# A change to a kernel

A Trainium2 kernel in raw Bass. Each change is traced through the code before it is run; then its result is given, and at the end why.

## The kernel

This version passes the check below. Parts that the changes do not touch are left out, as marked.

~~~python
from contextlib import ExitStack
import concourse.bass as bass
from concourse import mybir
P = 128
NT = 8
T = P * NT
D = 256
DC = D // P
LN_EPS = 1e-5
MAGIC = 12582912.0
F32 = mybir.dt.float32
BF16 = mybir.dt.bfloat16
I32 = mybir.dt.int32
U8 = mybir.dt.uint8
# ... lines 15 to 21 left out
        self.eng, self.sem, self.n = eng, sem, 0
# ... lines 23 to 27 left out
    def step(self, ins):
        self.mark(ins)
        self.wait()
def build(nc, A, out):
    ctx = ExitStack()
    sems = {}
    def sem(name):
        if name not in sems:
            sems[name] = ctx.enter_context(nc.semaphore(name))
        return sems[name]
    def sb(name, shape, dt=F32):
        return ctx.enter_context(nc.sbuf_tensor(name, shape, dt))
    with ctx:
        psum = ctx.enter_context(nc.psum_tensor("psum", [P, 8 * 512], F32))
        bank = [psum[:, i * 512:(i + 1) * 512] for i in range(8)]
        x = sb("x", [P, NT, D])
        xn = sb("xn", [P, NT, D])
        xnT = sb("xnT", [P, DC, T])
        ctok = sb("ctok", [P, NT, D])
        cT = sb("cT", [P, DC, T])
        ident = sb("ident", [P, P])
        identb = sb("identb", [P, P], BF16)
# ... lines 50 to 63 left out
            def f32(self, *shape):
                n = 1
                for s in shape:
                    n *= s
                v = self.buf[:, self.at:self.at + n]
                self.at += n
                assert self.at <= self.size, self.at
                return shaped(v, shape)
            def bf16(self, *shape):
                n = 1
                for s in shape:
                    n *= s
                words = (n + 1) // 2
                v = self.buf[:, self.at:self.at + words].bitcast(BF16)
                self.at += words
                assert self.at <= self.size, self.at
                return shaped(v, shape)
# ... lines 81 to 86 left out
        def bcast(ap, axis, n):
            dims = [list(d) for d in ap.ap]
            dims.insert(axis, [0, n])
            return bass.AP(tensor=ap.tensor, offset=ap.offset, ap=dims)
        def ln_vector(dve, seq, k):
# ... lines 92 to 99 left out
            nc.vector.tensor_scalar(var_eps[:], mv[:, :, 1], LN_EPS, None, ALU.add).then_inc(sem("var_ready"), 1)
            dve.wait_ge(sem("std_ready"), k + 1)
            seq.step(nc.vector.reciprocal(rstd[:], std[:]))
            seq.step(nc.vector.tensor_tensor(newt[:], rstd[:], rstd[:], ALU.mult))
            seq.step(nc.vector.tensor_tensor(newt[:], newt[:], var_eps[:], ALU.mult))
            seq.step(nc.vector.tensor_scalar(newt[:], newt[:], -0.5, 1.5, ALU.mult, ALU.add))
            seq.step(nc.vector.tensor_tensor(rstd[:], rstd[:], newt[:], ALU.mult))
            for t in range(NT):
                nc.vector.tensor_scalar(xn[:, t, :], x[:, t, :], mv[:, t, 0:1], rstd[:, t:t + 1],
                                        ALU.subtract, ALU.mult).then_inc(sem("xn_ready"), 1)
# ... lines 110 to 116 left out
        def evacuate_T(act, dst, blocks, ready, k):
            for half in range(2):
                for c in range(DC):
                    act.wait_ge(blocks, 4 * k + 2 * half + c + 1)
                    nc.scalar.copy(dst[:, c, half * 512:(half + 1) * 512], bank[2 * half + c][:]).then_inc(ready, 1)
# ... lines 122 to 134 left out
        cTr = r.f32(DC, T)
# ... lines 136 to 139 left out
        z = r.f32(DC, T)
# ... lines 141 to 151 left out
        def l0x_scalar(act):
# ... lines 153 to 157 left out
            for half in range(2):
                for c in range(DC):
                    act.wait_ge(sem("cTr_blocks"), 2 * half + c + 1)
                    nc.scalar.copy(cTr[:, c, half * 512:(half + 1) * 512], bank[4 + 2 * half + c]).then_inc(sem("cTr_ready"), 1)
            ln_scalar(act, 0)
        def l0x_gpsimd(pool):
            nc.gpsimd.memset(ident[:], 0.0).then_inc(sem("pool_consts"), 1)
            nc.gpsimd.memset(identb[:], 0.0).then_inc(sem("pool_consts"), 1)
# ... lines 166 to 171 left out
            nc.gpsimd.affine_select(out=identb[:], in_=identb[:], compare_op=ALU.not_equal, fill=1.0, base=0,
# ... lines 173 to 178 left out
            nc.gpsimd.tensor_tensor(kpad[:, P:P + 1], kpad[:, P:P + 1], dcol[:], ALU.add).then_inc(sem("kpad_ready"), 2)
            pool.wait_ge(sem("cTr_ready"), 4)
            for h in range(H0):
                if h >= KVS:
                    pool.wait_ge(sem("conv_done"), h - KVS + 1)
                for c in range(DC):
                    rows = cTr[:, c, :].rearrange("p (b s) -> p b s", b=NT)[:, :, h * HD0:(h + 1) * HD0]
                    nc.gpsimd.tensor_tensor(kv[:, h % KVS, c, :].rearrange("p (b j i) -> p b j i", b=NT, j=HD0),
                                            bcast(rows, 3, HD0), bcast(rows, 2, HD0),
# ... lines 188 to 216 left out
        def l0x_vector(dve, seq):
            ln_vector(dve, seq, 0)
            dve.wait_ge(sem("xnT_ready"), 4)
            for h in range(H0):
# ... lines 221 to 224 left out
                for c in range(DC):
                    q = xnT[:, c, :].rearrange("p (b s) -> p b s", b=NT)[:, :, h * HD0:(h + 1) * HD0]
                    nc.vector.tensor_tensor(prod[:, s, c, :].rearrange("p (b j i) -> p b j i", b=NT, j=HD0),
                                            bank[2 * s + c][:].rearrange("p (b j i) -> p b j i", b=NT, j=HD0),
                                            bcast(q, 2, HD0), ALU.mult).then_inc(sem("prod_ready"), 1)
                dve.wait_ge(sem("prod_ready"), DC * (h + 1))
                nc.vector.tensor_reduce(
                    z.rearrange("p c (b s) -> p (c b) s", b=NT)[:, :, h * HD0:(h + 1) * HD0],
                    prod[:, s].rearrange("p c (b j i) -> p (c b) j i", b=NT, j=HD0),
                    AX.X, ALU.add).then_inc(sem("z_ready"), 1)
            dve.wait_ge(sem("tg_ready"), 1)
            for t in range(0, NT, 2):
                dve.wait_ge(sem("conv_out"), t + 2)
                seq.mark(nc.vector.scalar_tensor_tensor(x[:, t:t + 2, :].rearrange("p a d -> p (a d)"),
                                                        bank[4 + t // 2][:], tg[:, 0:1],
                                                        x[:, t:t + 2, :].rearrange("p a d -> p (a d)"),
                                                        ALU.mult, ALU.add))
            seq.wait()
        class Moe:
            BIG = 8192.0
            def __init__(self, name, E, K, C, gate, rows_buf, r, stores, earlier=None):
# ... lines 246 to 251 left out
                self.x_dram = nc.dram_tensor(f"{name}_x_dram", [self.slots + K * T, D], F32)
# ... lines 253 to 273 left out
            def sem(self, what):
                return sem(f"moe_{what}")
# ... lines 276 to 282 left out
            def clear_rows(self, sp):
                sp.wait_ge(sem("zeros_ready"), 1)
                sp.dma_start(self.x_dram[0:self.slots, :].rearrange("(g p) d -> p g d", p=P),
                             bcast(zeros[:], 1, self.blocks)).then_inc(self.sem("cleared"), 16)
            def constants(self, pool):
                nc.gpsimd.iota(self.code_base[:], pattern=[[-self.C, self.E]], base=int(self.BIG), channel_multiplier=0,
                               allow_small_or_imprecise_dtypes=True).then_inc(self.sem("consts"), 1)
                nc.gpsimd.iota(self.spare[:], pattern=[[P, NT], [T, self.K]], base=self.slots, channel_multiplier=1,
                               allow_small_or_imprecise_dtypes=True).then_inc(self.sem("consts"), 1)
            def positions_tensor(self, pe, ps):
# ... lines 293 to 297 left out
                for j in range(NT - 1):
                    last = nc.tensor.matmul(ps[:, (j + 1) * E:NT * E], onesb[:], bcast(self.selb[:, j, :], 1, NT - 1 - j),
                                            start=False, stop=(j == NT - 2), skip_group_check=True)
                last.then_inc(self.sem("pos_ready"), 1)
            def slots_vector(self, dve, seq, ps):
# ... lines 303 to 307 left out
                seq.step(nc.vector.scalar_tensor_tensor(self.code, pos, -1.0, bcast(self.code_base[:], 1, NT), ALU.mult, ALU.add))
# ... lines 309 to 315 left out
                seq.step(nc.vector.tensor_scalar(self.slot, self.kcode, -1.0, self.BIG, ALU.mult, ALU.add))
                seq.step(nc.vector.tensor_tensor(self.idx_f, self.slot, self.spare[:], ALU.subtract))
                seq.step(nc.vector.tensor_tensor(self.idx_f, self.idx_f, self.kept, ALU.mult))
                nc.vector.tensor_tensor(self.idx_to[:], self.idx_f, self.spare[:], ALU.add).then_inc(self.sem("idx_ready"), 1)
                nc.vector.tensor_tensor(self.idx_from[:], self.slot, self.kept, ALU.mult).then_inc(self.sem("idx_ready"), 1)
                seq.step(nc.vector.tensor_tensor(self.match, bcast(self.code, 2, K), bcast(self.kcode, 3, E), ALU.is_equal))
                seq.step(nc.vector.tensor_tensor(self.match, self.match, bcast(self.wkeep, 2, K), ALU.mult))
                seq.step(nc.vector.tensor_reduce(self.kweight, self.match, AX.X, ALU.add))
# ... lines 324 to 349 left out
            def rows_scalar(self, act):
                n = 0
                for g0 in range(0, self.blocks, 4):
                    for c in range(DC):
                        self.wait(act, "rowsT_blocks", n + 1)
                        w = min(4, self.blocks - g0) * P
                        nc.scalar.copy(self.rowsT[:, c, g0 * P:g0 * P + w], bank[2 + n % 2][:, 0:w]).then_inc(self.sem("rowsT_ready"), 1)
# ... lines 357 to 370 left out
            def combine_vector(self, dve):
                n = 0
                for t in range(NT):
                    for k in range(self.K):
# ... lines 375 to 377 left out
                        nc.vector.scalar_tensor_tensor(x[:, t, :], self.gathered[:, n % 8, :], self.kweight[:, t, k:k + 1],
                                                       x[:, t, :], ALU.mult, ALU.add).then_inc(self.sem("added"), 1)
                        n += 1
                self.wait(dve, "added", n)
        class Dense:
# ... lines 383 to 385 left out
            def sem(self, what):
                return sem(f"dense_{what}")
# ... lines 388 to 429 left out
            def vector(self, dve, seq):
# ... lines 431 to 438 left out
                def down(m):
                    for v in range(4 * m, 4 * m + 4):
# ... lines 441 to 444 left out
                        if self.scale is None:
                            nc.vector.scalar_tensor_tensor(x[:, t:t + 2, :].rearrange("p a d -> p (a d)"), bank[4 + v % 4][:],
                                                           tg[:, self.gate:self.gate + 1],
                                                           x[:, t:t + 2, :].rearrange("p a d -> p (a d)"),
                                                           ALU.mult, ALU.add).then_inc(self.sem("x_added"), 1)
                        else:
                            for i in range(2):
                                ins = nc.vector.scalar_tensor_tensor(x[:, t + i, :], bank[4 + v % 4][:, i * D:(i + 1) * D],
                                                                     self.scale(m, t + i), x[:, t + i, :], ALU.mult, ALU.add)
# ... lines 454 to 464 left out
        before = sb("before", [P, P], BF16)
# ... lines 466 to 484 left out
        sh_hid = r.f32(2, T)
# ... lines 486 to 553 left out
        def l0f_scalar(act):
# ... lines 555 to 559 left out
            with act.Fori(0, E0 // RING0) as it:
                for s in range(RING0 + 1):
# ... lines 562 to 567 left out
                    if s:
                        act.wait_ge(sem("w0_used"), e)
                        nc.scalar.copy(y0[0:C0, bass.ds(e - 1, 1), :].rearrange("p o d -> p (o d)"), bank[2 + (s - 1) % 2][0:C0, 0:D])\
# ... lines 571 to 574 left out
        def l0f_vector(dve, seq):
# ... lines 576 to 580 left out
            seq.step(nc.vector.tensor_tensor(biased, scores0, bcast(ebias[:], 1, NT), ALU.add))
# ... lines 582 to 587 left out
            seq.mark(nc.vector.tensor_tensor(top, hi1, hi2, ALU.max))
            seq.mark(nc.vector.tensor_tensor(mid, hi1, hi2, ALU.min))
            seq.step(nc.vector.tensor_tensor(low, lo1, lo2, ALU.max))
            seq.step(nc.vector.tensor_tensor(second, mid, low, ALU.max))
            seq.step(nc.vector.tensor_tensor(gval[:, :, 0:NG0], top.rearrange("p (t g) -> p t g", t=NT),
                                             second.rearrange("p (t g) -> p t g", t=NT), ALU.add))
            top_mask(seq, gval, gtop, grep, NG0, TOPG, gmask)
            seq.step(nc.vector.tensor_tensor(mval[:, :, 0:E0].rearrange("p t (g m) -> p t g m", m=GE),
                                             biased.rearrange("p t (g m) -> p t g m", m=GE), bcast(gmask, 3, GE), ALU.mult))
            seq.step(nc.vector.tensor_scalar(mval[:, :, 0:E0], mval[:, :, 0:E0], 0.0, None, ALU.add))
            top_mask(seq, mval, mtop, mrep, E0, K0, moe0.sel)
            nc.vector.tensor_copy(moe0.selb, moe0.sel).then_inc(moe0.sem("sel_ready"), 1)
            seq.step(nc.vector.tensor_tensor(moe0.weight, moe0.sel, scores0, ALU.mult))
            seq.step(nc.vector.tensor_reduce(wsum, moe0.weight, AX.X, ALU.add))
            seq.step(nc.vector.tensor_scalar(wsum, wsum, 1e-20, None, ALU.add))
            seq.step(nc.vector.reciprocal(wsum, wsum))
            seq.step(nc.vector.scalar_tensor_tensor(moe0.weight, moe0.weight, 2.5, bcast(wsum, 2, E0), ALU.mult, ALU.mult))
            moe0.slots_vector(dve, seq, bank[5])
            shared0.vector(dve, seq)
            with dve.Fori(0, E0 // RING0) as it:
                for s in range(RING0):
                    e = it * RING0 + s
                    dve.wait_ge(sem("silu0_done"), e + 1)
                    if s >= 2:
                        dve.wait_ge(sem("w0_used"), e - 1)
                    nc.vector.tensor_tensor(exp_h[:, s % 2, :], exp_s[:, s % 2, :], bank[s % 2][:, 64:64 + C0], ALU.mult)\
                      .then_inc(sem("h0_ready"), 1)
            moe0.combine_vector(dve)
        def top_mask(seq, val, top8, rep, n, k, mask):
            for t in range(NT):
                seq.mark(nc.vector.max(top8[:, t, :], val[:, t, 0:n]))
            seq.wait()
            seq.step(nc.vector.memset(top8[:, :, k:8], NONE))
            for t in range(NT):
                seq.mark(nc.vector.match_replace(rep[:, t, :], top8[:, t, :], val[:, t, :], TAKEN))
            seq.wait()
            seq.step(nc.vector.tensor_scalar(mask, rep[:, :, 0:n], TAKEN, None, ALU.is_equal))
        H2, HD2 = 16, 16
        ROWS = 64
        LN255 = 5.541263545158426
        wq2 = sb("wq2", [P, DC, D])
        wkv2 = sb("wkv2", [P, DC, 2 * D])
        wp2 = sb("wp2", [P, DC, D])
        bqk2 = sb("bqk2", [P, 2, D])
        bv2 = sb("bv2", [P, DC])
        bp2 = sb("bp2", [1, D])
        ones_row = sb("ones_row", [1, P])
        r = Region(arena, ARENA)
        qT2 = r.bf16(H2 // 2, T)
        kT2 = r.bf16(H2 // 2, T)
        v2 = r.bf16(NT, D)
        vT2 = r.f32(DC, T)
        sv2 = r.f32(DC)
        isv2 = r.f32(DC)
        am2 = r.f32(2, NT * H2)
        s2 = r.f32(2, NT * H2)
        is2 = r.f32(2, NT * H2)
        zs2 = r.f32(H2, NT)
        rz2 = r.f32(H2, NT)
        nmax2 = r.f32(H2 * NT)
        bias2 = r.f32(H2 * NT)
        overlay = r.at
        qf2 = r.f32(NT, D)
        kf2 = r.f32(NT, D)
        tmp2 = xn[:]
        qa2 = r.bf16(NT, H2, ROWS)
        ka2 = r.bf16(NT, H2, ROWS)
# ... lines 655 to 667 stand in the diff
                             (wp2[:], A["l1_wp"].rearrange("(c p) n -> p c n", p=P)),
                             (bqk2[:, 0, :], A["l1_bq"].rearrange("(o n) -> o n", o=1).to_broadcast([P, D])),
                             (bqk2[:, 1, :], A["l1_bkv"][0:D].rearrange("(o n) -> o n", o=1).to_broadcast([P, D])),
                             (bv2[:], A["l1_bv"]),
                             (bp2[:], A["l1_bp"].rearrange("(o n) -> o n", o=1))):
                sp.dma_start(dst, src).then_inc(sem("l1x_loaded"), 16)
        L1X_LOADS = 16 * 7
        def l1x_gpsimd(pool):
            nc.gpsimd.memset(ones_row[:], 1.0).then_inc(sem("ones_row_ready"), 1)
        def l1x_tensor(pe):
            ln_tensor(pe, 2)
            pe.wait_ge(sem("xnT_ready"), 12)
            pe.wait_ge(sem("l1x_loaded"), L1X_LOADS)
            for j, (src, w) in enumerate(((xnT, wq2[:, :, :]), (cT, wkv2[:, :, 0:D]))):
                for t in range(NT):
                    for c in range(DC):
                        last = nc.tensor.matmul(bank[4 * j + t // 2][:, t % 2 * D:(t % 2 + 1) * D], src[:, c, t * P:(t + 1) * P],
                                                w[:, c, :], start=(c == 0), stop=(c == DC - 1))
                    if t % 2:
                        last.then_inc(sem("qk2_done"), 1)
            pe.wait_ge(sem("qkf2_ready"), 4)
            for f in range(DC):
                for half in range(2):
                    for c in range(DC):
                        last = nc.tensor.matmul(bank[2 * f + half], wkv2[:, c, D + f * P:D + (f + 1) * P],
                                                cT[:, c, half * 512:(half + 1) * 512], start=(c == 0), stop=(c == DC - 1))
                    last.then_inc(sem("v2_done"), 1)
            for n in range(H2):
                src = qa2 if n < H2 // 2 else ka2
                if n == 0:
                    pe.wait_ge(sem("qkf2_ready"), 8)
                if n % (H2 // 2) == 0:
                    pe.wait_ge(sem("qa2_ready"), 3) if n == 0 else pe.wait_ge(sem("ka2_ready"), 4)
                if n >= 4:
                    pe.wait_ge(sem("qkT2_ready"), n - 3)
                for t in range(NT):
                    last = nc.tensor.transpose(bf(4 + n % 4)[:, t * P:(t + 1) * P],
                                               src[:, t, 2 * (n % 8):2 * (n % 8) + 2, :].rearrange("p a b -> p (a b)"), identb[:])
                last.then_inc(sem("qkT2_blocks"), 1)
            pe.wait_ge(sem("vi2_ready"), 1)
            for t in range(NT):
                for c in range(DC):
                    last = nc.tensor.transpose(bf(t // 4)[:, (t % 4 * DC + c) * P:(t % 4 * DC + c + 1) * P],
                                               vi2[:, c, t * P:(t + 1) * P], identb[:])
                if t % 4 == 3:
                    last.then_inc(sem("v2_blocks"), 1)
            pe.wait_ge(sem("v2_ready"), 2)
            pe.wait_ge(sem("qkT2_ready"), H2)
            def scores(n):
                h, t = n // NT, n % NT
                lo = ROWS * (h % 2)
                if n >= 2:
                    pe.wait_ge(sem("e2_ready"), n - 1)
                for half in range(2):
                    last = nc.tensor.matmul(bank[2 * (n % 2) + half], qT2[lo:lo + 3 * HD2, h // 2, t * P:(t + 1) * P],
                                            kT2[lo:lo + 3 * HD2, h // 2, half * 512:(half + 1) * 512], start=True, stop=True)
# ... lines 724 to 752 stand in the diff
            for t in range(NT):
                ps = bank[4 + t // 2][:, t % 2 * D:(t % 2 + 1) * D]
                nc.tensor.matmul(ps, ones_row[:], bp2[:], start=True, stop=False)
                for c in range(DC):
                    last = nc.tensor.matmul(ps, oT2[:, c, t * P:(t + 1) * P], wp2[:, c, :], start=False, stop=(c == DC - 1))
                if t % 2:
                    last.then_inc(sem("proj2_done"), 1)
        def l1x_scalar(act):
            ln_scalar(act, 2)
            act.wait_ge(sem("l1x_loaded"), L1X_LOADS)
            for f in range(DC):
                for half in range(2):
                    act.wait_ge(sem("v2_done"), 2 * f + half + 1)
                    nc.scalar.activation(vT2[:, f, half * 512:(half + 1) * 512], bank[2 * f + half], ACT.Identity,
                                         bias=bv2[:, f:f + 1]).then_inc(sem("vf2_ready"), 1)
            act.wait_ge(sem("kd2_ready"), 1)
            kd = kf2.rearrange("p t (h d) -> p (t h) d", h=H2)
            ka = ka2.rearrange("p t h r -> p (t h) r")
            nc.scalar.copy(ka[:, :, 0:HD2], kd).then_inc(sem("ka2_high"), 1)
            act.wait_ge(sem("kd2_ready"), 2)
            nc.scalar.copy(ka[:, :, HD2:2 * HD2], tmp2.rearrange("p t (h d) -> p (t h) d", h=H2)).then_inc(sem("ka2_high"), 1)
            for n in range(H2):
                act.wait_ge(sem("qkT2_blocks"), n + 1)
                dst = (qT2 if n < H2 // 2 else kT2)[:, n % 8, :]
                nc.scalar.copy(dst, bf(4 + n % 4)).then_inc(sem("qkT2_ready"), 1)
# ... lines 778 to 798 stand in the diff
                    nc.scalar.activation(oT2[:, c, half * 512:(half + 1) * 512], bank[2 * half + c], ACT.Copy,
                                         scale=sv2[:, c:c + 1]).then_inc(sem("oT2_ready"), 1)
        def l1x_vector(dve, seq):
            ln_vector(dve, seq, 2)
            dve.wait_ge(sem("l1x_loaded"), L1X_LOADS)
            seq.mark(nc.vector.memset(qa2, 0.0))
            seq.mark(nc.vector.memset(ka2, 0.0))
            for j, dst in enumerate((qf2, kf2)):
                for b in range(4):
                    dve.wait_ge(sem("qk2_done"), 4 * j + b + 1)
                    nc.vector.tensor_tensor(dst[:, 2 * b:2 * b + 2, :], bank[4 * j + b].rearrange("p (a d) -> p a d", a=2),
                                            bcast(bqk2[:, j, :], 1, 2), ALU.add).then_inc(sem("qkf2_ready"), 1)
            dve.wait_ge(sem("qkf2_ready"), 8)
            for j, src in enumerate((qf2, kf2)):
                seq.mark(nc.vector.tensor_reduce(am2[:, j, :], src.rearrange("p t (h d) -> p (t h) d", h=H2), AX.X, ALU.max,
                                                 apply_absolute_value=True))
            seq.wait()
            for j, by in enumerate((HD2 ** -0.5 / 127.0, 1.0 / 127.0)):
                seq.mark(nc.vector.tensor_scalar(s2[:, j, :], am2[:, j, :], by, 1e-8, ALU.mult, ALU.max))
            seq.wait()
            seq.step(nc.vector.reciprocal(is2[:].rearrange("p j n -> p (j n)"), s2[:].rearrange("p j n -> p (j n)")))
            seq.step(nc.vector.tensor_scalar(is2[:, 0, :], is2[:, 0, :], HD2 ** -0.5, None, ALU.mult))
            def integers(j, src):
                v3 = src.rearrange("p t (h d) -> p (t h) d", h=H2)
                flat = src.rearrange("p t d -> p (t d)")
                seq.step(nc.vector.tensor_tensor(v3, v3, bcast(is2[:, j, :], 2, HD2), ALU.mult))
                seq.step(nc.vector.tensor_scalar(flat, flat, 127.0, -127.0, ALU.min, ALU.max))
                seq.step(nc.vector.tensor_scalar(flat, flat, MAGIC, MAGIC, ALU.add, ALU.subtract))
            integers(0, qf2)
            qa = qa2.rearrange("p t h r -> p (t h) r")
            nc.vector.tensor_copy(qa[:, :, 0:3 * HD2].rearrange("p n (a d) -> p n a d", a=3),
                                  bcast(qf2.rearrange("p t (h d) -> p (t h) d", h=H2), 2, 3)).then_inc(sem("qa2_ready"), 3)
            integers(1, kf2)
            k3 = kf2.rearrange("p t (h d) -> p (t h) d", h=H2)
            t3 = tmp2.rearrange("p t (h d) -> p (t h) d", h=H2)
            ka = ka2.rearrange("p t h r -> p (t h) r")
            nc.vector.tensor_tensor(k3, k3, bcast(s2[:, 1, :], 2, HD2), ALU.mult).then_inc(sem("kd2_ready"), 1)
            dve.wait_ge(sem("ka2_high"), 1)
            nc.vector.tensor_tensor(t3, k3, ka[:, :, 0:HD2], ALU.subtract).then_inc(sem("kd2_ready"), 1)
            dve.wait_ge(sem("ka2_high"), 2)
            dve.wait_ge(sem("kd2_ready"), 2)
            nc.vector.tensor_tensor(ka[:, :, 2 * HD2:3 * HD2], t3, ka[:, :, HD2:2 * HD2], ALU.subtract).then_inc(sem("ka2_ready"), 4)
            dve.wait_ge(sem("vf2_ready"), 4)
            seq.step(nc.vector.tensor_reduce(sv2, vT2, AX.X, ALU.max, apply_absolute_value=True))
            seq.step(nc.vector.tensor_scalar(sv2, sv2, 1.0 / 127.0, 1e-8, ALU.mult, ALU.max))
            seq.step(nc.vector.reciprocal(isv2, sv2))
            for c in range(DC):
                seq.mark(nc.vector.tensor_scalar(vT2[:, c, :], vT2[:, c, :], isv2[:, c:c + 1], 127.0, ALU.mult, ALU.min))
            seq.wait()
            seq.step(nc.vector.tensor_scalar(vT2, vT2, -127.0, MAGIC, ALU.max, ALU.add))
            dve.wait_ge(sem("qa2_ready"), 3)
            nc.vector.tensor_scalar(vi2, vT2, MAGIC, None, ALU.subtract).then_inc(sem("vi2_ready"), 1)
            for b in range(2):
                dve.wait_ge(sem("v2_blocks"), b + 1)
                nc.vector.tensor_copy(v2[:, 4 * b:4 * b + 4, :].rearrange("p t d -> p (t d)"), bf(b)).then_inc(sem("v2_ready"), 1)
            def top(n):
                h, t = n // NT, n % NT
                dve.wait_ge(sem("scores2_done"), n + 1)
                seq.step(nc.vector.tensor_reduce(nmax2[:, n:n + 1], psum[:, n % 2 * T:(n % 2 + 1) * T], AX.X, ALU.max, negate=True))
                nc.vector.tensor_scalar(bias2[:, n:n + 1], nmax2[:, n:n + 1], s2[:, 0, t * H2 + h:t * H2 + h + 1], LN255,
# ... lines 859 to 873 stand in the diff
            for n in range(U + 1):
                if n < U:
# ... lines 876 to 884 stand in the diff
                                                        tg[:, 1:2], x[:, 2 * b:2 * b + 2, :].rearrange("p a d -> p (a d)"),
                                                        ALU.mult, ALU.add))
            seq.wait()
        def small_softmax_vector(dve, seq, n, E, ps, shifted, probs, mx, total):
            dve.wait_ge(sem("router_logits"), n)
            lg = ps[:, 0:NT * E].rearrange("p (t e) -> p t e", t=NT)
            seq.step(nc.vector.tensor_reduce(mx, lg, AX.X, ALU.max))
            nc.vector.tensor_tensor(shifted, lg, bcast(mx, 2, E), ALU.subtract).then_inc(sem("router_shifted"), 1)
            dve.wait_ge(sem("router_exp"), n)
            seq.step(nc.vector.tensor_reduce(total, probs, AX.X, ALU.add))
            seq.step(nc.vector.reciprocal(total, total))
            seq.step(nc.vector.tensor_tensor(probs, probs, bcast(total, 2, E), ALU.mult))
        def small_softmax_scalar(act, n, shifted, probs):
            act.wait_ge(sem("router_shifted"), n)
            nc.scalar.activation(probs, shifted, ACT.Exp).then_inc(sem("router_exp"), 1)
        def router_tensor(pe, E, w, ps):
            for t in range(NT):
                for c in range(DC):
                    last = nc.tensor.matmul(ps[:, t * E:(t + 1) * E], xnT[:, c, t * P:(t + 1) * P], w[:, c, :],
                                            start=(c == 0), stop=(c == DC - 1))
            last.then_inc(sem("router_logits"), 1)
        E3, N3 = 16, 18
        rw3 = sb("rw3", [P, DC, E3])
        rbias3 = sb("rbias3", [P, E3])
        r = Region(arena, ARENA)
        probs3 = r.f32(NT, E3)
        shifted3 = r.f32(NT, E3)
        mx3 = r.f32(NT)
        total3 = r.f32(NT)
        val3 = r.f32(NT, E3 + 8)
        top3 = r.f32(NT, 8)
        rep3 = r.f32(NT, E3 + 8)
        mix3 = r.f32(NT, E3)
        hid3 = r.f32(2, T)
        scr3 = r.f32(2, 512)
        W3 = 10 * 1024 // 768
        w3_at = [(RING0 + s) % W3 for s in range(W3)]
        def w3(m):
            a = w3_at[m % W3] * 768
            return wring[:, a:a + 768]
        def loaded3(pe, m):
            slot = w3_at[m % W3]
            pe.wait_ge(sem(f"ring_loaded{slot}"), 16 * (m // W3 + 1 + (E0 // RING0 if slot < RING0 else 0)))
        def scale3(m, t):
            return mix3[:, t, m:m + 1] if m < E3 else tg[:, 5:6]
        dense3 = Dense("dense3", N3, 5, w3, loaded3, hid3, scr3, scale=scale3, earlier=2)
        def l1f_sync(sp):
            sp.dma_start(rw3[:], A["l1_router"].rearrange("(c p) e -> p c e", p=P)).then_inc(sem("l1f_small_loaded"), 16)
            sp.dma_start(rbias3[:], A["l1_rbias"].rearrange("(o n) -> o n", o=1).to_broadcast([P, E3])).then_inc(sem("l1f_small_loaded"), 16)
        def l1f_sync2(sp):
            for m in range(N3):
                if m == W3 - RING0:
                    sp.wait_ge(sem("w0_used"), E0)
                if m >= W3:
                    dense3.wait(sp, "down_done", 4 * (m - W3) + 4)
                sp.dma_start(w3(m), A["l1_experts"][m]).then_inc(sem(f"ring_loaded{w3_at[m % W3]}"), 16)
        def l1f_tensor(pe):
            ln_tensor(pe, 3)
            pe.wait_ge(sem("xnT_ready"), 16)
            pe.wait_ge(sem("l1f_small_loaded"), 32)
            router_tensor(pe, E3, rw3, bank[6])
            dense3.tensor(pe)
        def l1f_scalar(act):
            ln_scalar(act, 3)
            small_softmax_scalar(act, 1, shifted3, probs3)
            dense3.scalar(act)
        def l1f_vector(dve, seq):
# ... lines 952 to 955 left out
            seq.step(nc.vector.tensor_tensor(val3[:, :, 0:E3], bank[6][:, 0:NT * E3].rearrange("p (t e) -> p t e", t=NT),
                                             bcast(rbias3[:], 1, NT), ALU.add))
            top_mask(seq, val3, top3, rep3, E3, 2, mix3)
            seq.step(nc.vector.tensor_tensor(mix3, mix3, probs3, ALU.mult))
            seq.step(nc.vector.tensor_reduce(total3, mix3, AX.X, ALU.add))
            seq.step(nc.vector.reciprocal(total3, total3))
            seq.step(nc.vector.scalar_tensor_tensor(mix3, mix3, tg[:, 5:6], bcast(total3, 2, E3), ALU.mult, ALU.mult))
# ... lines 963 to 970 left out
        mask4 = r.f32(NT, P)
        mask6u = r.f32(NT * P // 4).bitcast(U8)
        mask6 = r.f32(NT, P)
# ... lines 974 to 977 left out
        qT4 = r.f32(DC, T)
        kT4 = r.f32(DC, T)
# ... lines 980 to 987 left out
        class Attention:
            def __init__(self, name, gate, q, k, v, earlier):
                self.name, self.gate, self.q, self.k, self.v, self.earlier = name, gate, q, k, v, earlier
            def sem(self, what):
                return sem(f"attn_{what}")
# ... lines 993 to 1011 left out
            def scalar(self, act):
                for b in range(NT):
                    self.wait(act, "nmax_ready", b // 4 + 1)
                    nc.scalar.activation(p4[:, b, :], s4[:, b, :], ACT.Exp, bias=nmax4[:, b:b + 1],
                                         accum_out=sum4[:, b:b + 1]).then_inc(self.sem("p_ready"), 1)
                for i in range(2):
                    self.wait(act, "p_blocks", i + 1)
                    nc.scalar.copy(pT4[:, 4 * i:4 * i + 4, :].rearrange("p b q -> p (b q)"), bank[6 + i]).then_inc(self.sem("pT_ready"), 1)
            def vector(self, dve, seq, mask, offset=None, valid=None):
                for i in range(2):
                    four = slice(4 * i, 4 * i + 4)
                    self.wait(dve, "scores_done", i + 1)
                    seq.step(nc.vector.scalar_tensor_tensor(s4[:, four, :], bank[4 + i].rearrange("p (b k) -> p b k", b=4), D ** -0.5,
                                                            mask[:, four, :], ALU.mult, ALU.add if offset is None else ALU.mult))
                    if offset is not None:
                        seq.step(nc.vector.tensor_tensor(s4[:, four, :], s4[:, four, :], offset[:, four, :], ALU.add))
                    nc.vector.tensor_reduce(nmax4[:, four], s4[:, four, :], AX.X, ALU.max, negate=True).then_inc(self.sem("nmax_ready"), 1)
                self.wait(dve, "p_ready", NT)
                seq.step(nc.vector.reciprocal(coef4, sum4))
# ... lines 1031 to 1033 left out
                for b in range(NT):
                    self.wait(dve, "out_done", b // 2 * 2 + 2)
                    seq.mark(nc.vector.scalar_tensor_tensor(x[:, b, :], bank[b // 2][:, b % 2 * D:(b % 2 + 1) * D], coef4[:, b:b + 1],
                                                            x[:, b, :], ALU.mult, ALU.add))
# ... lines 1038 to 1040 left out
        def l2x_sync(sp):
            sp.wait_ge(sem("proj2_done"), 4)
            for dst, src in ((mask4, A["mask4"].rearrange("b q k -> q b k")),
                             (mask6u, A["mask6"].rearrange("(o b) k -> o (b k)", o=1).to_broadcast([P, NT * P])),
# ... lines 1045 to 1079 left out
        def l2x_scalar(act):
            ln_scalar(act, 4)
            act.wait_ge(sem("l2x_loaded"), L2X_LOADS)
            for j, dst in enumerate((qT4, kT4)):
                for f in range(DC):
                    for half in range(2):
                        act.wait_ge(sem("qk4_done"), 4 * j + 2 * f + half + 1)
                        nc.scalar.activation(dst[:, f, half * 512:(half + 1) * 512], bank[4 * j + 2 * f + half], ACT.Identity,
                                             bias=bqk4[:, j, f:f + 1]).then_inc(sem("qk4_ready"), 1)
            for b in range(4):
                act.wait_ge(sem("v4_done"), b + 1)
                nc.scalar.copy(v4[:, 2 * b:2 * b + 2, :].rearrange("p t d -> p (t d)"), bank[b]).then_inc(sem("v4_ready"), 1)
# ... lines 1092 to 1094 left out
        def l2x_vector(dve, seq):
            ln_vector(dve, seq, 4)
            dve.wait_ge(sem("l2x_loaded"), L2X_LOADS)
            attn4.vector(dve, seq, mask4)
# ... lines 1099 to 1110 left out
        xqT5 = r.bf16(DC, T)
# ... lines 1112 to 1147 left out
        def l2f_gpsimd2(pool):
            pool.wait_ge(sem("gam5_ready"), 1)
            for j in range(3):
                nc.gpsimd.tensor_scalar(w5[:, j, :], w5[:, j, :], igam5[:, j:j + 1], 1.0, ALU.mult, ALU.min).then_inc(sem("w5_steps"), 1)
                pool.wait_ge(sem("w5_steps"), 2 * j + 1)
                nc.gpsimd.tensor_scalar(w5[:, j, :], w5[:, j, :], -1.0, MAGIC, ALU.max, ALU.add).then_inc(sem("w5_steps"), 1)
                pool.wait_ge(sem("w5_steps"), 2 * j + 2)
                nc.gpsimd.tensor_scalar(w5q[:, j, :], w5[:, j, :], MAGIC, None, ALU.subtract).then_inc(sem("w5q_ready"), 1)
        def l2f_tensor(pe):
            for n in range(2):
                pe.wait_ge(sem("xq5_ready"), 1)
                for t in range(4):
                    for c in range(DC):
                        last = nc.tensor.transpose(bf(n)[:, (c * 4 + t) * P:(c * 4 + t + 1) * P], xq5[:, 4 * n + t, c * P:(c + 1) * P], identb[:])
# ... lines 1162 to 1174 left out
            def turn(t):
                pe.wait_ge(sem("hq5_ready"), t + 1)
                if t >= 2:
                    pe.wait_ge(sem("hqT5_ready"), t - 1)
                for c in range(HC):
                    last = nc.tensor.transpose(bf(4 + t % 2)[:, c * P:(c + 1) * P], hq5[:, t % 2, c * P:(c + 1) * P], identb[:])
                last.then_inc(sem("hqT5_blocks"), 1)
# ... lines 1182 to 1191 left out
            for t in range(NT + 1):
                if t < NT:
                    up(t)
                if t:
                    turn(t - 1)
                    down(t - 1)
        def l2f_scalar(act):
            ln_scalar(act, 5)
            for n in range(2):
                act.wait_ge(sem("xqT5_blocks"), n + 1)
                nc.scalar.copy(xqT5[:, :, n * 512:(n + 1) * 512], bf(n).rearrange("p (c t) -> p c t", c=DC)).then_inc(sem("xqT5_ready"), 1)
            for t in range(NT + 1):
# ... lines 1204 to 1206 left out
                if t:
# ... lines 1208 to 1210 left out
                    nc.scalar.copy(hqT5[:, (t - 1) % 2, :], bf(4 + (t - 1) % 2)).then_inc(sem("hqT5_ready"), 1)
        def round_clip(seq, dst, buf, inv, lo, hi, last):
            seq.step(nc.vector.tensor_scalar(buf, buf, inv, hi, ALU.mult, ALU.min))
            seq.step(nc.vector.tensor_scalar(buf, buf, lo, MAGIC, ALU.max, ALU.add))
            last(nc.vector.tensor_scalar(dst, buf, MAGIC, None, ALU.subtract))
        def gam_vector(dve, seq):
            dve.wait_ge(sem("wsum_done"), 1)
            seq.step(nc.vector.tensor_scalar(gam5[:], bank[4][:, 0:3], 1.0 / (D * HID), 1e-5, ALU.mult, ALU.max))
            nc.vector.reciprocal(igam5[:], gam5[:]).then_inc(sem("gam5_ready"), 1)
        def l2f_vector(dve, seq):
# ... lines 1221 to 1225 left out
            seq.step(nc.vector.reciprocal(igx5, gx5))
# ... lines 1227 to 1234 left out
            seq.step(nc.vector.tensor_scalar(flat, flat, -128.0, MAGIC, ALU.max, ALU.add))
            nc.vector.tensor_scalar(xq5.rearrange("p t d -> p (t d)"), flat, MAGIC, None, ALU.subtract).then_inc(sem("xq5_ready"), 1)
            dve.wait_ge(sem("l2f_bias_loaded"), 48)
            def linear(t, j, dst, ready):
                dve.wait_ge(sem("up5_done"), 2 * t + j + 1)
                ins = nc.vector.scalar_tensor_tensor(dst[:, t % 2, :], psum[:, j * HID:(j + 1) * HID], sx5[:, j, t:t + 1],
                                                     bias5[:, j, :], ALU.mult, ALU.add)
# ... lines 1242 to 1245 left out
            def hidden(t):
# ... lines 1247 to 1252 left out
                seq.mark(nc.vector.reciprocal(igh5[:, i:i + 1], gh5[:, i:i + 1]))
# ... lines 1254 to 1259 left out
            def output(t):
                i = t % 2
                dve.wait_ge(sem("down5_done"), t + 1)
                nc.vector.scalar_tensor_tensor(y5[:, i, :], bank[6 + i][:, 0:D], so5[:, i:i + 1], bout5, ALU.mult, ALU.add)\
                  .then_inc(sem("y5_ready"), 1)
                dve.wait_ge(sem("y5_ready"), t + 1)
                seq.step(nc.vector.scalar_tensor_tensor(x[:, t, :], y5[:, i, :], tg[:, 6:7], x[:, t, :], ALU.mult, ALU.add))
# ... lines 1267 to 1274 left out
        def l3x_gpsimd(pool):
            pool.wait_ge(sem("l2x_loaded"), L2X_LOADS)
            nc.gpsimd.tensor_copy(mask6.rearrange("p b k -> p (b k)"), mask6u).then_inc(sem("mask6_steps"), 1)
            pool.wait_ge(sem("mask6_steps"), 1)
            nc.gpsimd.tensor_scalar(off6, mask6, -1.0, 1e30, ALU.add, ALU.mult).then_inc(sem("mask6_steps"), 1)
# ... lines 1280 to 1286 left out
        def l3x_vector(dve, seq):
            ln_vector(dve, seq, 6)
            dve.wait_ge(sem("mask6_steps"), 2)
            seq.step(nc.vector.tensor_reduce(valid6, mask6, AX.X, ALU.max))
            attn6.vector(dve, seq, mask6, off6, valid6)
# ... lines 1292 to 1447 left out
                l3f_scalar(act)
        @block.tensor
        def _(pe):
            l0x_tensor(pe)
            if LAST >= 2:
                l0f_tensor(pe)
            if LAST >= 3:
                l1x_tensor(pe)
            if LAST >= 4:
                l1f_tensor(pe)
            if LAST >= 5:
                l2x_tensor(pe)
            if LAST >= 6:
                l2f_tensor(pe)
            if LAST >= 7:
                l3x_tensor(pe)
            if LAST >= 8:
                l3f_tensor(pe)
        @block.vector
        def _(dve):
            print("sems", len(sems))
            seq = Chain(dve, sem("vector_steps"))
            l0x_vector(dve, seq)
            if LAST >= 2:
                l0f_vector(dve, seq)
            if LAST >= 3:
                l1x_vector(dve, seq)
            if LAST >= 4:
                l1f_vector(dve, seq)
            if LAST >= 5:
                l2x_vector(dve, seq)
            if LAST >= 6:
                l2f_vector(dve, seq)
            if LAST >= 7:
                l3x_vector(dve, seq)
            if LAST >= 8:
                l3f_vector(dve, seq)
            dve.engine_nop().then_inc(sem("x_final"), 1)
def kernel(**inputs):
    import numpy as np
    import concourse.bacc as bacc
    from concourse.bass_utils import run_bass_kernel_spmd
    def tr(name):
        return np.ascontiguousarray(np.asarray(inputs[name]).T)
    def same(name):
        return np.ascontiguousarray(inputs[name])
    def columns(b):
        return np.ascontiguousarray(b.reshape(-1, P).T)
    def chunks(w):
        return w.reshape(D, -1, P).transpose(1, 0, 2)
    def packed(a, b, down):
        n = a.shape[0]
        parts = [w.reshape(n, DC, P, P).transpose(0, 2, 1, 3).reshape(n, P, DC * P) for w in (a, b)]
        return np.ascontiguousarray(np.concatenate([*parts, down], axis=2))
    given = {
        "x": same("x"), "ctx": same("ctx_2048"), "g_xattn": same("g_xattn"), "g_ffn": same("g_ffn"),
        "ssm": same("L0_xattn_ssm_kernel"), "ssm_d": same("L0_xattn_D").reshape(16, 1),
        "l0_router": tr("L0_ffn_router_w"), "l0_ebias": same("L0_ffn_e_bias"),
        "l0_experts": packed(same("L0_ffn_W_gate"), same("L0_ffn_W_up"), same("L0_ffn_W_down")),
        "l0_shared": packed(*(chunks(tr("L0_ffn_shared_gate")), chunks(tr("L0_ffn_shared_up")), tr("L0_ffn_shared_down").reshape(2, P, D))),
        "l1_wq": same("L1_xattn_Wq"), "l1_wkv": same("L1_xattn_Wkv"), "l1_wp": same("L1_xattn_Wp"),
        "l1_bq": same("L1_xattn_bq"), "l1_bkv": same("L1_xattn_bkv"), "l1_bp": same("L1_xattn_bp"),
        "l1_bv": columns(same("L1_xattn_bkv")[D:]),
        "l1_router": tr("L1_ffn_router_w"), "l1_rbias": same("L1_ffn_router_bias"),
        "l1_experts": np.concatenate([
            packed(same("L1_ffn_Wu"), same("L1_ffn_Wg"), same("L1_ffn_Wd")),
# ... lines 1514 to 1520 stand in the diff
        "l3_experts": np.ascontiguousarray(np.concatenate([
            same("L3_ffn_w1").reshape(8, DC, P, 4 * D).transpose(0, 2, 1, 3).reshape(8, P, -1),
            same("L3_ffn_w2").reshape(8, 4 * D // P, P, D).transpose(0, 2, 1, 3).reshape(8, P, -1)], axis=2)),
    }
    nc = bacc.Bacc("TRN2", target_bir_lowering=False, num_devices=1)
    arrays, aps = {}, {}
    for name, a in given.items():
        arrays[f"in_{name}"] = a
        aps[name] = nc.dram_tensor(f"in_{name}", a.shape, mybir.dt.from_np(a.dtype), kind="ExternalInput").ap()
    out = nc.dram_tensor("out_0", (NT, P, D), F32, kind="ExternalOutput").ap()
    build(nc, aps, out)
    r = run_bass_kernel_spmd(nc, [arrays], core_ids=[0])
    return r.results[0]["out_0"]
~~~

## The check

Each version is built for the chip and then run in the instruction-level simulator with its race detector on. The run must end, and the outputs must be finite and agree with the reference within bounds. A version can fail by a data race, a semaphore race, a deadlock, NaN or inf, wrong values, a read of memory that it has not written, or a refusal by the build. The simulator fills memory that was never written with NaN and refuses most reads of bytes that still belong to an earlier tile.

## Change 1, to the kernel above

~~~diff
--- before.py
+++ after.py
@@ -655,13 +655,15 @@
         r = Region(arena, ARENA)
         r.at = overlay
         vi2 = r.bf16(DC, T)
-        e2 = r.f32(2, T)
-        r2 = r.bf16(2, T)
-        rT2 = r.bf16(2, T)
+        SLOTS2 = 3
+        e2 = r.f32(SLOTS2, T)
+        r2 = r.bf16(SLOTS2, T)
+        rT2 = r.bf16(SLOTS2, T)
         o2 = r.f32(NT, D)
         oT2 = r.f32(DC, T)
         def bf(i):
             return bank[i].bitcast(BF16)
+        GH2 = 512 // (NT * HD2)
         def l1x_sync(sp):
             for dst, src in ((wq2[:], A["l1_wq"].rearrange("(c p) n -> p c n", p=P)),
                              (wkv2[:], A["l1_wkv"].rearrange("(c p) n -> p c n", p=P)),
@@ -724,29 +726,29 @@
                 last.then_inc(sem("scores2_done"), 1)
             def turn(n):
                 pe.wait_ge(sem("r2_ready"), n + 1)
-                if n >= 2:
-                    pe.wait_ge(sem("rT2_ready"), n - 1)
+                if n >= SLOTS2:
+                    pe.wait_ge(sem("rT2_ready"), n - SLOTS2 + 1)
                 for j in range(NT):
-                    last = nc.tensor.transpose(bf(4 + n % 2)[:, j * P:(j + 1) * P], r2[:, n % 2, j * P:(j + 1) * P], identb[:])
+                    last = nc.tensor.transpose(bf(4 + n % SLOTS2)[:, j * P:(j + 1) * P], r2[:, n % SLOTS2, j * P:(j + 1) * P], identb[:])
                 last.then_inc(sem("rT2_blocks"), 1)
             def values(n):
                 h, t = n // NT, n % NT
                 pe.wait_ge(sem("rT2_ready"), n + 1)
-                if t == 0 and h >= 2:
-                    pe.wait_ge(sem("o2_ready"), h - 1)
+                if t == 0 and h % GH2 == 0 and h:
+                    pe.wait_ge(sem("o2_ready"), h // GH2)
                 for j in range(NT):
-                    last = nc.tensor.matmul(bank[6 + h % 2][:, t * HD2:(t + 1) * HD2], rT2[:, n % 2, j * P:(j + 1) * P],
+                    last = nc.tensor.matmul(bank[7][:, (h % GH2 * NT + t) * HD2:(h % GH2 * NT + t + 1) * HD2], rT2[:, n % SLOTS2, j * P:(j + 1) * P],
                                             v2[:, j, h * HD2:(h + 1) * HD2], start=(j == 0), stop=(j == NT - 1))
                 last.then_inc(sem("values2_done"), 1)
             U = H2 * NT
-            for n in range(U + 2):
+            for n in range(U + 3):
                 if n < U:
                     scores(n)
-                if 1 <= n <= U:
-                    turn(n - 1)
-                if n >= 2:
-                    values(n - 2)
-            pe.wait_ge(sem("o2_ready"), H2)
+                if 2 <= n < U + 2:
+                    turn(n - 2)
+                if n >= 3:
+                    values(n - 3)
+            pe.wait_ge(sem("o2_ready"), H2 // GH2)
             pe.wait_ge(sem("ones_row_ready"), 1)
             transpose_T(pe, o2, sem("oT2_blocks"))
             pe.wait_ge(sem("oT2_ready"), 4)
@@ -778,21 +780,21 @@
             def exp(n):
                 h, t = n // NT, n % NT
                 act.wait_ge(sem("bias2_ready"), n + 1)
-                if n >= 2:
-                    act.wait_ge(sem("r2_ready"), n - 1)
-                nc.scalar.activation(e2[:, n % 2, :], psum[:, n % 2 * T:(n % 2 + 1) * T], ACT.Exp, bias=bias2[:, n:n + 1],
+                if n >= SLOTS2:
+                    act.wait_ge(sem("r2_ready"), n - SLOTS2 + 1)
+                nc.scalar.activation(e2[:, n % SLOTS2, :], psum[:, n % 2 * T:(n % 2 + 1) * T], ACT.Exp, bias=bias2[:, n:n + 1],
                                      scale=s2[:, 0, t * H2 + h:t * H2 + h + 1], accum_out=zs2[:, h, t:t + 1]).then_inc(sem("e2_ready"), 1)
             def copy_T(n):
                 act.wait_ge(sem("rT2_blocks"), n + 1)
-                if n >= 2:
-                    act.wait_ge(sem("values2_done"), n - 1)
-                nc.scalar.copy(rT2[:, n % 2, :], bf(4 + n % 2)).then_inc(sem("rT2_ready"), 1)
+                if n >= SLOTS2:
+                    act.wait_ge(sem("values2_done"), n - SLOTS2 + 1)
+                nc.scalar.copy(rT2[:, n % SLOTS2, :], bf(4 + n % SLOTS2)).then_inc(sem("rT2_ready"), 1)
             U = H2 * NT
-            for n in range(U + 1):
+            for n in range(U + 2):
                 if n < U:
                     exp(n)
-                if n:
-                    copy_T(n - 1)
+                if n >= 2:
+                    copy_T(n - 2)
             for half in range(2):
                 for c in range(DC):
                     act.wait_ge(sem("oT2_blocks"), 2 * half + c + 1)
@@ -859,15 +861,17 @@
                                         ALU.mult, ALU.add).then_inc(sem("bias2_ready"), 1)
             def to_integers(n):
                 dve.wait_ge(sem("e2_ready"), n + 1)
-                if n >= 2:
-                    dve.wait_ge(sem("rT2_blocks"), n - 1)
-                nc.vector.tensor_scalar(r2[:, n % 2, :], e2[:, n % 2, :], MAGIC, MAGIC, ALU.add, ALU.subtract)\
+                if n >= SLOTS2:
+                    dve.wait_ge(sem("rT2_blocks"), n - SLOTS2 + 1)
+                nc.vector.tensor_scalar(r2[:, n % SLOTS2, :], e2[:, n % SLOTS2, :], MAGIC, MAGIC, ALU.add, ALU.subtract)\
                   .then_inc(sem("r2_ready"), 1)
-            def scale_out(h):
-                seq.step(nc.vector.reciprocal(rz2[:, h, :], zs2[:, h, :]))
-                dve.wait_ge(sem("values2_done"), NT * (h + 1))
-                nc.vector.tensor_tensor(o2[:, :, h * HD2:(h + 1) * HD2], bank[6 + h % 2][:, 0:NT * HD2].rearrange("p (t d) -> p t d", t=NT),
-                                        bcast(rz2[:, h, :], 2, HD2), ALU.mult).then_inc(sem("o2_ready"), 1)
+            def scale_out(g):
+                seq.step(nc.vector.reciprocal(rz2[:, g * GH2:(g + 1) * GH2, :], zs2[:, g * GH2:(g + 1) * GH2, :]))
+                dve.wait_ge(sem("values2_done"), GH2 * NT * (g + 1))
+                nc.vector.tensor_tensor(
+                    o2.rearrange("p t (h d) -> p h t d", d=HD2)[:, g * GH2:(g + 1) * GH2],
+                    bank[7].rearrange("p (h t d) -> p h t d", h=GH2, t=NT),
+                    bcast(rz2[:, g * GH2:(g + 1) * GH2, :], 3, HD2), ALU.mult).then_inc(sem("o2_ready"), 1)
             dve.wait_ge(sem("qkT2_ready"), H2)
             dve.wait_ge(sem("vi2_ready"), 1)
             U = H2 * NT
@@ -876,9 +880,9 @@
                     top(n)
                 if n:
                     to_integers(n - 1)
-                if n >= NT + 3 and (n - 3) % NT == 0:
-                    scale_out((n - 3) // NT - 1)
-            scale_out(H2 - 1)
+                if n > 3 and (n - 3) % (GH2 * NT) == 0:
+                    scale_out((n - 3) // (GH2 * NT) - 1)
+            scale_out(H2 // GH2 - 1)
             for b in range(4):
                 dve.wait_ge(sem("proj2_done"), b + 1)
                 seq.mark(nc.vector.scalar_tensor_tensor(x[:, 2 * b:2 * b + 2, :].rearrange("p a d -> p (a d)"), bank[4 + b],
@@ -1514,7 +1518,7 @@
             packed(chunks(same("L1_ffn_Su")[0]), chunks(same("L1_ffn_Sg")[0]), same("L1_ffn_Sd")[0].reshape(2, P, D))]),
         "l2_wq": tr("L2_xattn_Wq"), "l2_wk": tr("L2_xattn_Wk"), "l2_wv": tr("L2_xattn_Wv"),
         "l2_bq": columns(same("L2_xattn_bq")), "l2_bk": columns(same("L2_xattn_bk")), "l2_bv": same("L2_xattn_bv"),
-        "mask4": same("mask_BxSxS2_ff0"), "mask6": same("mask_BxS2_bk0").view(np.uint8),
+        "mask4": same("mask_BxSxS2_ff0"), "mask6": same("mask_BxS2_bk0"),
         "l2_gate_w": tr("L2_ffn_gate_w"), "l2_val_w": tr("L2_ffn_val_w"), "l2_out_w": tr("L2_ffn_out_w"),
         "l2_gate_b": same("L2_ffn_gate_b"), "l2_val_b": same("L2_ffn_val_b"), "l2_out_b": same("L2_ffn_out_b"),
         "l3_router": same("L3_ffn_Wg"),
~~~

### Trace

1. The hunks, in order.
 - Region: `SLOTS2 = 3`; `e2`, `r2`, `rT2` go from two slots to three; `GH2 = 512 // (NT * HD2)` is new.
 - `turn`: slots and banks by `n % SLOTS2`, so banks 4 to 6.
 - `values`: `bank[7]` only, four heads per bank; its wait on `o2_ready` is per group.
 - PE loop: `U + 3` trips, `turn(n - 2)`, `values(n - 3)`, final `o2_ready` of `H2 // GH2`.
 - ACT: `exp` and `copy_T` by three slots; loop `U + 2`, `copy_T(n - 2)`.
 - DVE: `to_integers` by three slots; `scale_out(g)` handles four heads; its trigger changes.
 - Host: `mask6` loses `.view(np.uint8)`.

2. Arena space and overlay. In words from `overlay`: `vi2` 0-1024, `e2` 1024-4096, `r2` 4096-5632, `rT2` 5632-7168, `o2` 7168-9216, `oT2` 9216-11264. The other view of these bytes is `qf2` 0-2048, `kf2` 2048-4096, `qa2` 4096-8192, `ka2` 8192-12288. The new end, 11264, lies below 12288, which already passes `assert self.at <= self.size`. Space closes.

3. Are the old views dead before the new writes? `e2` slot 2 (3072-4096) lies on `kf2`. ACT reads `kd` itself, and the last DVE read of `k3` increments `kd2_ready` to 2, which ACT waits for before its second `ka` copy. `r2` lies on `qa2`: DVE has `dve.wait_ge(sem("qkT2_ready"), H2)` before its loop, and those copies follow the PE transposes that read `qa2` and `ka2`. `rT2` also lies on `qa2`; ACT waited for `qkT2_blocks` 16 first. `o2` reaches into `ka2`, and the same DVE wait covers it. `oT2` is written after `oT2_blocks`, far later. The `l2x_sync` loads wait for `proj2_done` 4. Closed.

4. Three-slot handshakes, tried at n=3.
 - `exp(3)` overwrites `e2` slot 0: waits `r2_ready` 3-3+1=1, so `to_integers(0)` has finished.
 - `to_integers(3)` overwrites `r2` slot 0: waits `rT2_blocks` 1, so `turn(0)` has read it.
 - `turn(3)` writes bank 4: waits `rT2_ready` 1, so ACT has copied bank 4 out.
 - `copy_T(3)` overwrites `rT2` slot 0: waits `values2_done` 1, so `values(0)` has read it.
 Each forward wait stays `n + 1`. Each of these semaphores is raised by one engine's instructions, one each. The Trainium skill (PSUM) says to guard by bank × quadrant with the increment on the producing instruction; that is done here. Score banks keep `n % 2` and `e2_ready` `n - 1`, so banks 0-3 are unaffected.

5. First trips for deadlock. PE: scores(0); scores(1); scores(2), turn(0); scores(3), turn(1), values(0). DVE: top(0); top(1), to_integers(0); top(2), to_integers(1). ACT: exp(0); exp(1); exp(2), copy_T(0). scores(2) needs exp(0), which needs top(0). turn(0) needs to_integers(0), which sits before top(2). copy_T(0) needs turn(0), after scores(2). values(0) needs copy_T(0), which needs exp(2) before it in ACT's queue, hence top(2), hence scores(2), already issued. No cycle.

6. Can the single value bank deadlock at a group edge? PE trip 35 is scores(35), turn(33), values(32); values(32) has h=4, t=0 and waits `o2_ready` 1. DVE raises that in scale_out(0) at n=35, after top(35) and to_integers(34). top(35) needs scores(35), which precedes the blocked values(32). scores(35) needs exp(33). to_integers(34) needs exp(34) and `rT2_blocks` 32, thus turn(31), PE trip 33. exp(34) needs top(34) and `r2_ready` 32; ACT's earlier copy_T(31) needs turn(31) and `values2_done` 29. scale_out(0) then needs `values2_done` 32, thus values(31), PE trip 34. Every prerequisite lies before values(32). The edges at 67 and 99 repeat this.

7. Last trips. PE n runs to 130: turn covers 0..127 (`2 <= n < U + 2`), values 0..127. ACT n runs to 129: copy_T 0..127. DVE n runs to 128: to_integers 0..127; scale_out fires at 35, 67, 99 for g=0, 1, 2 (`n > 3` excludes n=3), and `scale_out(H2 // GH2 - 1)` gives g=3, waiting `values2_done` 128. Final `o2_ready` is 4. Counts agree.

8. PSUM contents. Does `start=(j == 0)` on a later unit destroy earlier ones in bank 7? Each group of eight matmuls finishes before the next begins, and the Trainium skill (PSUM) states `first_mm` clears bits and not data. The column is `(h % 4 * 8 + t) * 16`, with maximum end 512, one bank exactly. DVE reads bank 7 only after all 32 units, and PE reenters it only after `o2_ready`. First use: bank 7 was last read by ACT in the qkT2 copies, and PE waited `qkT2_ready` 16. At the end, projection reuses banks 4-7 after `o2_ready` 4; the copies from 4-6 precede values(127). Closed.

9. `scale_out` shapes. Output: `o2` as p, h, t, d sliced to [P,4,8,16], steps 16, 256, 1. Input 0: bank 7 as (h t d), 4×8×16. Input 1: `rz2` slice [P,4,8] with a zero step added at axis 3, [P,4,8,16]. Three free dims each, as the skill's `s3s3d3_tt` layout has. One tensor input is PSUM and one SBUF, as VectorE permits. Head h, token tile t and d match on all three. `zs2` for heads 4g..4g+3 needs exp up to 32g+31; DVE has by then seen `e2_ready` 32g+35 (128 for g=3). Values agree.

10. Host hunk. `"mask6": same("mask_BxS2_bk0")` now goes to `mybir.dt.from_np(a.dtype)` as it stands. The old view could keep the shape only for a 1-byte element, since the load broadcasts `(o b) k` to `[P, NT * P]`. For uint8 nothing changes. For bool, the result hangs on whether `from_np` maps bool to a 1-byte type accepted by a DMA into `mask6u`, which is `bitcast(U8)`. The input's dtype and that mapping are not printed; the Trainium skill does not say. A refusal would come at build, before anything runs. The bytes 0 and 1 would be the same, so wrong values are unlikely. The question stays open.

11. Weighing. The riskiest new access is the PE write of bank 7 at a group start beside DVE's read; `pe.wait_ge(sem("o2_ready"), h // GH2)` closes it, and step 6 shows it reachable. Pipeline, slots, overlay and shapes hold. The one remaining risk is a build refusal over the mask's dtype, which no printed line establishes. The forecast is a pass, with that reservation.

Verdict before the run: it passes the check (chance of passing: 69 in 100).

### Result

The version passed the check.

## Why change 1 passed

A near version failed with a data race:

~~~text
PsumBankConflict: PSUM bank conflict (core 0): DVE READ(psum) and the earlier PE WRITE(psum) both use PSUM bank 7, partitions 0-31, and nothing orders them: the earlier instruction is PE instruction #746 and engine DVE is only synchronized with PE instructions through #730.
Prior Instruction I-3039 :  PE Matmult out=[dt.float32@psum_set+3728:[[4096, 128], [1, 16]]] in=[dt.bfloat16@arena_set+18192:[[51200, 128], [1, 16]], dt.bfloat16@arena_set+37256:[[51200, 128], [1, 128]]] start_tensor_calc=False stop_tensor_calc=True tile_size=(128, 128) tile_position=(0, 0)  update:S[values2_done]++1
[cut]
~~~

From that version to this one (the hunks that bear on the fault; one other is left out):

~~~diff
--- before.py
+++ after.py
@@ -664,6 +664,5 @@
         def bf(i):
             return bank[i].bitcast(BF16)
-        def values2(h):
-            return bank[7][:, h % 4 * NT * HD2:(h % 4 + 1) * NT * HD2]
+        GH2 = 512 // (NT * HD2)
         def l1x_sync(sp):
             for dst, src in ((wq2[:], A["l1_wq"].rearrange("(c p) n -> p c n", p=P)),
@@ -736,8 +735,8 @@
                 h, t = n // NT, n % NT
                 pe.wait_ge(sem("rT2_ready"), n + 1)
-                if t == 0 and h >= 4:
-                    pe.wait_ge(sem("o2_ready"), h - 3)
+                if t == 0 and h % GH2 == 0 and h:
+                    pe.wait_ge(sem("o2_ready"), h // GH2)
                 for j in range(NT):
-                    last = nc.tensor.matmul(values2(h)[:, t * HD2:(t + 1) * HD2], rT2[:, n % SLOTS2, j * P:(j + 1) * P],
+                    last = nc.tensor.matmul(bank[7][:, (h % GH2 * NT + t) * HD2:(h % GH2 * NT + t + 1) * HD2], rT2[:, n % SLOTS2, j * P:(j + 1) * P],
                                             v2[:, j, h * HD2:(h + 1) * HD2], start=(j == 0), stop=(j == NT - 1))
                 last.then_inc(sem("values2_done"), 1)
@@ -867,9 +866,11 @@
                 nc.vector.tensor_scalar(r2[:, n % SLOTS2, :], e2[:, n % SLOTS2, :], MAGIC, MAGIC, ALU.add, ALU.subtract)\
                   .then_inc(sem("r2_ready"), 1)
-            def scale_out(h):
-                seq.step(nc.vector.reciprocal(rz2[:, h, :], zs2[:, h, :]))
-                dve.wait_ge(sem("values2_done"), NT * (h + 1))
-                nc.vector.tensor_tensor(o2[:, :, h * HD2:(h + 1) * HD2], values2(h).rearrange("p (t d) -> p t d", t=NT),
-                                        bcast(rz2[:, h, :], 2, HD2), ALU.mult).then_inc(sem("o2_ready"), 1)
+            def scale_out(g):
+                seq.step(nc.vector.reciprocal(rz2[:, g * GH2:(g + 1) * GH2, :], zs2[:, g * GH2:(g + 1) * GH2, :]))
+                dve.wait_ge(sem("values2_done"), GH2 * NT * (g + 1))
+                nc.vector.tensor_tensor(
+                    o2.rearrange("p t (h d) -> p h t d", d=HD2)[:, g * GH2:(g + 1) * GH2],
+                    bank[7].rearrange("p (h t d) -> p h t d", h=GH2, t=NT),
+                    bcast(rz2[:, g * GH2:(g + 1) * GH2, :], 3, HD2), ALU.mult).then_inc(sem("o2_ready"), 1)
             dve.wait_ge(sem("qkT2_ready"), H2)
             dve.wait_ge(sem("vi2_ready"), 1)
@@ -880,7 +881,7 @@
                 if n:
                     to_integers(n - 1)
-                if n >= NT + 4 and (n - 4) % NT == 0:
-                    scale_out((n - 4) // NT - 1)
-            scale_out(H2 - 1)
+                if n > 3 and (n - 3) % (GH2 * NT) == 0:
+                    scale_out((n - 3) // (GH2 * NT) - 1)
+            scale_out(H2 // GH2 - 1)
             for b in range(4):
                 dve.wait_ge(sem("proj2_done"), b + 1)
~~~

The riskiest place is bank 7, which now holds four heads: `GH2 = 512 // (NT * HD2)` = 512 // 128 = 4. PE writes it unit by unit while DVE must read it out.

In the near version `scale_out(h)` read one head after `dve.wait_ge(sem("values2_done"), NT * (h + 1))`, while PE held back only for `h >= 4`. Column 3728 - 3584 = 144 = (1 * 8 + 1) * 16, so PE #746 wrote t = 1 of a head with h % 4 = 1; its `v2` operand, at 18192 - 16384 = 7 * 256 + 16, makes that head 1, unit 9. The DVE reader is cut off, but it fits only `scale_out(0)`, which waits for 8 units: `scale_out(1)` waits for 16, which covers unit 9. The columns differ, but the bank and partitions 0-31 are shared.

The deciding rule is the message's, and the Trainium skill (PSUM) agrees: two engines must be ordered per bank × quadrant, disjoint columns included.

Here `dve.wait_ge(sem("values2_done"), GH2 * NT * (g + 1))` lets DVE read only after 32 units, and `pe.wait_ge(sem("o2_ready"), h // GH2)` stops PE at `values(32)` until that read is done. DVE reaches `scale_out(0)` at n = 35 without needing `values(32)`. Before the change, `bank[6 + h % 2]` with the `h - 1` wait gave neighbouring heads separate banks.

The trace in hindsight. The forecast was right. Step 8 decided it: "DVE reads bank 7 only after all 32 units, and PE reenters it only after `o2_ready`". Step 6 showed that this wait cannot close a cycle, with `values(31)` at PE trip 34 and `values(32)` at trip 35. Recounted: arena end 11264 against 12288, trips 35, 67 and 99, final `o2_ready` 4, and `e2_ready` 35 at the first `scale_out`. Step 10 rested on an input dtype and a `from_np` mapping that are not printed and left them open; the pass settles that the build and simulator accept `mask6` without the view. A run on a chip was not run.

To carry over. When several heads' results are packed into one PSUM bank, check that the reader waits for every write of the group and the writer waits for that read before the next group, since separate columns do not keep engines apart. Then trace the queues to see that the group wait can be met.
